# A change to a kernel

A Trainium2 kernel in raw Bass. Each change is traced through the code before it is run; then its result is given, and at the end why.

## The inputs

From the reference program:

~~~python
kernel_name = 'mk_decoder_postln_d1_seqx_r4_e4b050'
~~~

The reference program's inputs, by name, type and shape:

~~~text
x: float32 [16, 128, 256]
ctx_1024: float32 [16, 128, 256]
L0_attn_Wq: float32 [256, 1024]
L0_attn_Wkv: float32 [256, 2048]
L0_attn_Wo: float32 [1024, 256]
L0_attn_bo: float32 [256]
L0_xattn_igate_kernel: float32 [768, 4]
L0_xattn_igate_bias: float32 [4]
L0_xattn_fgate_kernel: float32 [768, 4]
L0_xattn_fgate_bias: float32 [4]
L0_xattn_rms_scale: float32 [64]
L0_ffn_gamma: float32 [256]
L0_ffn_beta: float32 [256]
L0_ffn_Wr: float32 [256, 8]
L0_ffn_br: float32 [8]
L0_ffn_W1: float32 [8, 256, 1024]
L0_ffn_b1: float32 [8, 1024]
L0_ffn_W2: float32 [8, 1024, 256]
L0_ffn_b2: float32 [8, 256]
~~~

## The kernel

This version passes the check below. Parts that the changes do not touch are left out, as marked.

~~~python
from contextlib import ExitStack
import concourse.bass as bass
from concourse import mybir
F32 = mybir.dt.float32
F32R = mybir.dt.float32r
I32 = mybir.dt.int32
U32 = mybir.dt.uint32
ALU = mybir.AluOpType
ACT = mybir.ActivationFunctionType
AX = mybir.AxisListType
P = 128
LN_EPS = 1e-5
# ... lines 13 to 16 left out
        self.eng, self.sem, self.base, self.k = eng, sem, 0, 0
    def start(self, base):
        self.base, self.k = base, 0
    def link(self, ins):
        self.k += 1
        ins.then_inc(self.sem, 1)
        self.eng.wait_ge(self.sem, self.base + self.k)
def decoder_layer(nc, x, ctx, wq, wkv, wo, bo, ig_w, ig_b, fg_w, fg_b, rms, gamma, beta,
                  wr, br, w1, b1, w2, b2, out):
    B, S, D = x.shape
    INNER = wq.shape[1]
    HD = 64
    NH = INNER // HD
    KC = D // P
# ... lines 31 to 35 left out
    E, _, F = w1.shape
    FC = F // P
    QUADS = B // 4
# ... lines 39 to 44 left out
    with es:
        def sb(name, shape, dt=F32):
            return es.enter_context(nc.sbuf_tensor(name, shape, dt))
        def sem(name):
            return es.enter_context(nc.semaphore(name))
        ident = sb("ident", [P, P])
        xres = sb("xres", [P, B, D])
        neghalf = sb("neghalf", [P, 16])
# ... lines 53 to 79 left out
        wq_hi, wkv_hi, wo_hi = (
# ... lines 81 to 83 left out
        wq_raw = arena3[:, 0:KC * INNER].rearrange("p (c n) -> p c n", c=KC)
        wo_raw = arena3[:, KC * INNER:KC * INNER + IC * D].rearrange("p (c n) -> p c n", c=IC)
        wk_raw = work[:, 0:KC * INNER].rearrange("p (c n) -> p c n", c=KC)
        wv_raw = norms[:, 0:KC * INNER].rearrange("p (c n) -> p c n", c=KC)
# ... lines 88 to 126 left out
        hot, of_hot = (carve(work, 4 * E).rearrange("p (k b e) -> p k b e", k=2, e=E) for _ in range(2))
        top, tot, inv = (carve(work, 2) for _ in range(3))
        best = carve(work, 4).rearrange("p (k b) -> p k b", k=2)
        wide = carve(work, E * N_TILES)
        tile_f, first_f = (carve(work, N_TILES) for _ in range(2))
        n1, tiles_e, ends, apart = (carve(work, E) for _ in range(4))
# ... lines 133 to 136 left out
        ysb = [carve(work, D) for _ in range(DEPTH)]
        off[0] = 2048
        xg = [carve(work, D) for _ in range(DEPTH)]
        off[0] = 0
        hid = [carve(arena3, F) for _ in range(2)]
        off[0] = 0
        y_all = carve(arena2, 2 * B * D).rearrange("p (k b d) -> p k b d", k=2, b=B)
        off[0] = 0
        yz, b2_sb, dterm = [carve(w_raw, D)[0:E, :] for _ in range(3)]
        ctx_aug = sb("ctx_aug", [P, 2, 2, KC, AUG])
        GR = 36
        gw = sb("gw", [P, 3 * KC, GR])
        gws = sb("gws", [P, KC, GR])
# ... lines 150 to 153 left out
        rms_rep = sb("rms_rep", [P, HD])
        wgt = sb("wgt", [P, B, E])
# ... lines 156 to 162 left out
        mv2 = sb("mv2", [P, 2, 2])
        var2 = sb("var2", [P, 4])
# ... lines 165 to 174 stand in the diff
        tri = sb("tri", [P, P])
        ones = sb("ones", [P, P])
# ... lines 177 to 180 left out
        chosen_sum = sb("chosen_sum", [P, B + 1, E])
# ... lines 182 to 184 left out
        idx = sb("idx", [P, 2, B])
        row_f = sb("row_f", [P, 2, B])
        y_row = sb("y_row", [P, 2, B], U32)
        share, part_of = (sb(name, [P, 2, B]) for name in ("share", "part_of"))
# ... lines 189 to 192 left out
        own_row = sb("own_row", [P, 2 * B])
# ... lines 194 to 197 left out
        wgtT = carve(norms, B * S)[0:E, :]
        gmax_dram = nc.dram_tensor("gmax_dram", [PAIRS, XH, 2 * S], F32, kind="Internal").ap()
        xg_dram = nc.dram_tensor("xg_dram", [N_ROWS, D], F32, kind="Internal").ap()
        y_dram = nc.dram_tensor("y_dram", [N_TILES * P, D], F32, kind="Internal").ap()
# ... lines 202 to 208 left out
        banks = es.enter_context(nc.psum_tensor("bank", [P, 8 * 512], F32))
        bank = [banks[:, 512 * i:512 * (i + 1)] for i in range(8)]
        ps_ring = [*bank[0:6], bank[7]]
        ps_score = banks[:, 2 * 512:4 * 512]
        ps_pT = banks[:, 4 * 512:6 * 512]
        ps_oT = bank[6]
        ps_wo = bank[7]
        wgt_banks = (bank[0], bank[1], bank[2], bank[7])
# ... lines 217 to 230 stand in the diff
        ring_free = [sem(f"ring_free{k}") for k in range(7)]
        scores_done = sem("scores_done")
# ... lines 233 to 254 left out
        small_loaded = sem("small_loaded")
        gws_ready = sem("gws_ready")
        rms_ready = sem("rms_ready")
# ... lines 258 to 269 left out
        gamma_loaded = sem("gamma_loaded")
# ... lines 271 to 274 left out
        var4_ready = sem("var4_ready")
        rstd4_ready = sem("rstd4_ready")
# ... lines 277 to 286 left out
        w_loaded = [sem(f"w{k + 1}_loaded") for k in range(2)]
# ... lines 288 to 296 left out
        hid_biased = sem("hid_biased")
        hidT_done = sem("hidT_done")
# ... lines 299 to 304 stand in the diff
        y_copied = sem("y_copied")
        z_gathered = sem("z_gathered")
# ... lines 307 to 310 left out
        wgtT_done = sem("wgtT_done")
        wgtT_copied = sem("wgtT_copied")
        part_done = sem("part_done")
        part_read = sem("part_read")
        out_ready = sem("out_ready")
        consts_ready = sem("consts_ready")
        tri_ready = sem("tri_ready")
        xg_loaded = [sem(f"xg_loaded{k}") for k in range(DEPTH)]
        y_stored = [sem(f"y_stored{k}") for k in range(DEPTH)]
        gathered = [sem(f"gathered{k}") for k in range(PAIRS)]
# ... lines 321 to 326 stand in the diff
                return [(kind, p, *a)] if 0 <= p < PAIRS else []
            if s == 0:
# ... lines 329 to 340 left out
        DRAIN = [("w", Z, 1, 0), ("C", Z), ("w", Z, 1, 1), ("N", A), ("T", Y), ("L", A), ("X", Z), ("U", Y, 0), ("G", Z),
                 ("R", A), ("U", Y, 1), ("T", Z), ("B", Z), ("S", Z), ("U", Z, 0), ("U", Z, 1), ("N", Y), ("L", Y),
# ... lines 343 to 345 left out
        FIRST = [("x", 0), ("q", 0, 0), ("k", 0, 0), ("q", 0, 1), ("k", 0, 1), ("v", 0, 0, 0)]
        ordinal, place, uses = {}, {}, [0] * 7
        for at_end, units in ((False, FIRST + [un for i in range(PAIRS) for s in range(STEPS) for part in fillers(i, s)
# ... lines 349 to 361 left out
        def ring(un):
            return [ps_ring[k] for k, _ in place[un]]
# ... lines 364 to 367 left out
                eng.wait_ge(ring_free[k], n + 1)
        block = es.enter_context(nc.Block())
# ... lines 370 to 379 stand in the diff
            for k in range(2):
                for b in range(2):
# ... lines 382 to 384 left out
            for w, b, r, to in ((ig_w, ig_b, 0, ib), (fg_w, fg_b, 32, fb)):
                sp.dma_start(gw[:, :, r:r + XH], w.rearrange("(c p) n -> p c n", p=P)).then_inc(small_loaded, 16)
                sp.dma_start(to[:, :], b[:, None]).then_inc(small_loaded, 16)
            sp.dma_start(wr_sb[:, :, :], wr.rearrange("(c p) n -> p c n", p=P)).then_inc(small_loaded, 16)
            sp.dma_start(br_rep[:, :], br[None, :].broadcast_to([P, E])).then_inc(small_loaded, 16)
            sp.dma_start(rms_rep[:, :], rms[None, :].broadcast_to([P, HD])).then_inc(small_loaded, 16)
            sp.dma_start(gamma_rep, gamma[None, :].broadcast_to([P, D])).then_inc(gamma_loaded, 16)
            sp.dma_start(beta_rep, beta[None, :].broadcast_to([P, D])).then_inc(gamma_loaded, 16)
# ... lines 393 to 438 left out
            sp.wait_ge(scattered, 16 * 2 * B)
# ... lines 440 to 449 left out
                for z in range(DEPTH):
                    slots(DEPTH * t + z, z, True)
            for j in range(LOOPED, N_TILES):
                slots(j, j % DEPTH, j + DEPTH < N_TILES)
            for q in range(QUADS):
                sp.wait_ge(out_ready, 2 * q + 2)
                sp.dma_start(out[4 * q:4 * q + 4].rearrange("b s d -> s b d"), xres[:, 4 * q:4 * q + 4, :])\
                    .then_inc(stored, 16)
            sp.wait_ge(stored, 16 * QUADS)
        @block.gpsimd
        def _(pool):
            pool.memset(ident[:, :], 0.0).then_inc(ident_ready, 1)
            pool.memset(gw[:, :, :], 0.0).then_inc(gw_cleared, 1)
            for at in (0, P + 1):
                pool.memset(ctx_aug[:, :, :, :, at:at + 1], 1.0).then_inc(aug_ready, 1)
            pool.memset(neghalf[:, :], -0.5).then_inc(ident_ready, 1)
            pool.memset(zeros[:, :], 0.0).then_inc(zeros_ready, 1)
            pool.wait_ge(ident_ready, 2)
            pool.affine_select(out=ident[:, :], in_=ident[:, :], compare_op=ALU.not_equal, fill=1.0,
# ... lines 469 to 472 left out
            pool.tensor_tensor(wo_lo[:, :, :], wo_raw, wo_hi.bitcast(F32), ALU.subtract).then_inc(wo_split, 1)
            pool.wait_ge(wo_split, 1)
            for to, n, step_, base in ((em8, E, 1, -E), (first_row, E, REGION, 1), (iotile, N_TILES, 1, 0),
                                       (iorow, N_TILES, P, 0)):
                pool.iota(to[:, :], [[step_, n]], base=base, channel_multiplier=0,
                          allow_small_or_imprecise_dtypes=True).then_inc(consts_ready, 1)
            pool.memset(chosen_sum[:, 0, :], 0.0).then_inc(consts_ready, 1)
# ... lines 480 to 482 left out
            pool.affine_select(out=tri[:, :], in_=tri[:, :], compare_op=ALU.is_gt, fill=0.0, base=0, pattern=[[1, P]],
# ... lines 484 to 498 left out
            def rest_of_second():
# ... lines 500 to 502 left out
                pool.tensor_tensor(both[:, :, 1, :], w_raw[:, KC * F:2 * KC * F].rearrange("p (g n) -> p g n", n=D),
                                   both[:, :, 0, :].bitcast(F32), ALU.subtract).then_inc(w_split, 1)
# ... lines 505 to 507 left out
            def split(e, part):
                n = (512, D)[part]
                half = slice(part * W_WORDS, (part + 1) * W_WORDS)
                both = w_ring[:, e % RING, half].rearrange("p (g k n) -> p g k n", k=2, n=n)
                raw = w_raw[:, part * KC * F:(part + 1) * KC * F].rearrange("p (g n) -> p g n", n=n)
                pool.wait_ge(w_loaded[part], 16 * e + 16)
                pool.tensor_copy(both[:, :, 0, :], raw).then_inc(w_rounded, 1)
                pool.wait_ge(w_rounded, 2 * e + part + 1)
                pool.tensor_tensor(both[:, :, 1, :], raw, both[:, :, 0, :].bitcast(F32), ALU.subtract)\
# ... lines 517 to 520 left out
            def rstd_of_pair(p):
                pool.wait_ge(var_ready, p + 1)
                pool.tensor_tensor(rstd[:, :], ve[:, :], neghalf[:, 0:2], ALU.pow).then_inc(rstd_ready, 1)
            def mask(p, b):
                pool.wait_ge(decay_done, 2 * p + b + 1)
                pool.affine_select(out=dec[:, b, :, :], in_=dec[:, b, :, :], compare_op=ALU.is_ge, fill=0.0, base=0,
                                   pattern=[[0, XH], [1, S]], channel_multiplier=-1).then_inc(masked, 1)
            def head_norm(p):
                pool.wait_ge(sumsq_ready, p + 1)
                pool.tensor_tensor(rsq[:, :], ssq[:, :], neghalf[:, 0:8], ALU.pow).then_inc(rsq_ready, 1)
            def both_norms(p):
                pool.wait_ge(var2_ready, p + 1)
                pool.tensor_tensor(rstd2[:, :], var2[:, :], neghalf[:, 0:4], ALU.pow).then_inc(rstd2_ready, 1)
            def scale_xn(p):
                xn2 = xn_all[:, 2 * p:2 * p + 2, :]
                pool.wait_ge(xn_normed, p + 1)
                pool.tensor_tensor(xn2, xn2, gamma_rep.unsqueeze(1).broadcast_to([P, 2, D]), ALU.mult)\
                    .then_inc(xn_scaled, 1)
                pool.wait_ge(xn_scaled, p + 1)
                pool.tensor_tensor(xn2, xn2, beta_rep.unsqueeze(1).broadcast_to([P, 2, D]), ALU.add)\
# ... lines 541 to 547 stand in the diff
                pool.wait_ge(slot_ready, p + 1)
                for b in range(2 * p, 2 * p + 2):
# ... lines 550 to 553 left out
            pool.wait_ge(gamma_loaded, 32)
# ... lines 555 to 597 left out
            for e in range(RING, E):
                pool.wait_ge(y_done, pool.value_load(tile_end[0:1, e - RING:e - RING + 1], min_val=1, max_val=N_TILES))
                pool.sem_inc(pool_seen, 1)
# ... lines 601 to 609 stand in the diff
                pool.sem_inc(pool_seen, 1)
            pool.indirect_dma_start(yz, None, y_dram, bass.IndirectOffsetOnAxis(ap=zslot[:, 0:1], axis=0))\
                .then_inc(z_gathered, 16)
            def gather(k, b, landed):
                pool.indirect_dma_start(y_all[:, k, b, :], None, y_dram,
# ... lines 615 to 635 stand in the diff
                rstd_of(q)
        @block.tensor
        def _(pe):
# ... lines 639 to 642 left out
            def unit(un):
                kind, p, *a = un
                dst = ring(un)[0]
                if kind == "x":
                    pe.wait_ge(xs_loaded, 16 * (p + 1))
                    for c in range(KC):
                        for b in range(2):
                            last = pe.transpose(dst[:, (2 * c + b) * P:(2 * c + b + 1) * P], xs[:, b, c * P:(c + 1) * P],
                                                ident[:, :])
                elif kind in "qk":
# ... lines 653 to 660 stand in the diff
                        for c in range(KC):
                            last = three(dst[:, j * 2 * S:(j + 1) * 2 * S], hi[:, c, n], lo[:, c, n],
# ... lines 663 to 670 stand in the diff
                                     c == 0, c == KC - 1)
                elif kind in "XC":
                    if kind == "X":
# ... lines 674 to 676 left out
                    for c in range(KC):
                        for b in range(2):
                            src = xres[:, 2 * p + b, c * P:(c + 1) * P] if kind == "X" else \
                                ctx_aug[:, p % 2, b, c, 1:P + 1]
                            last = pe.transpose(dst[:, (2 * c + b) * P:(2 * c + b + 1) * P], src, ident[:, :])
                elif kind == "G":
                    pe.wait_ge(gws_ready, 1)
# ... lines 684 to 687 left out
                    for c in range(KC):
                        pe.matmul(dst[0:GR, 0:2 * S], gw[:, c, :], x1T[p % 2][:, c, :], start=c == 0, stop=False)
                    for c in range(KC):
                        last = pe.matmul(dst[0:GR, 0:2 * S], gws[:, c, :], ctxT[p % 2][:, c, :], start=False,
                                         stop=c == KC - 1)
                elif kind == "S":
                    pe.wait_ge(em_ready, p + 1)
                    for k, rows in enumerate((gdiff, cum)):
                        for b in range(2):
                            at = (2 * k + b) * XH
                            last = pe.transpose(dst[:, at:at + XH], rows[:, b * S:(b + 1) * S], ident[0:XH, 0:XH])
                elif kind == "T":
# ... lines 700 to 722 left out
                elif kind == "N":
                    pe.wait_ge(xn_ready, p + 1)
                    for c in range(KC):
                        for b in range(2):
                            last = pe.transpose(dst[:, (2 * c + b) * P:(2 * c + b + 1) * P],
                                                xn_all[:, 2 * p + b, c * P:(c + 1) * P], ident[:, :])
                elif kind == "L":
# ... lines 730 to 736 left out
                else:
# ... lines 738 to 743 left out
                    if p == PAIRS - 1:
                        last = pe.matmul(dst[:, 2 * E:3 * E], ones[:, :], chosen_sum[:, B, :], start=True, stop=True)
                last.then_inc(proj_done, 1)
            def scores(n):
# ... lines 748 to 753 left out
                for h in range(4):
                    ch = 4 * half + h
                    for odd in range(2):
                        r = HD * odd
                        last = pe.matmul(ps_score[:, (4 * odd + h) * S:(4 * odd + h + 1) * S],
                                         qT[r:r + HD, ch, b * S:(b + 1) * S],
# ... lines 760 to 765 stand in the diff
                if half == 0 and b == 0:
                    for un in (("G", i - 1), ("R", i - 3)):
# ... lines 768 to 774 left out
            def run(part):
                for un in part:
                    if un[0] == "w":
                        out_proj(*un[1:])
                    else:
                        for k, n in place[un]:
                            if n > 0:
                                pe.wait_ge(ring_free[k], n)
                        unit(un)
            def weights_transposed(n):
# ... lines 785 to 789 left out
                for h in range(8):
                    last = pe.transpose(ps_pT[:, h * S:(h + 1) * S], probs[:, n % 2, h * S:(h + 1) * S], ident[:, :])
                last.then_inc(pT_done, 1)
            def weighted_sums(n):
# ... lines 794 to 798 left out
                for h in range(4):
                    for odd in range(2):
                        head = 8 * half + 2 * h + odd
                        last = pe.matmul(ps_oT[HD * odd:HD * (odd + 1), h * S:(h + 1) * S],
# ... lines 803 to 812 stand in the diff
                    before, after = fillers(i, s)
                    if n + 1 < STEPS * PAIRS:
                        scores(n + 1)
                    run(before)
# ... lines 817 to 825 stand in the diff
                fill(pauses.get(un, 0))
                run([un])
            fill(55)
            def slot_transposes(j, z):
                pe.wait_ge(xg_loaded[z], 4 * (j - z) + 16)
                for c in range(KC):
                    last = pe.transpose(bank[0][:, c * P:(c + 1) * P], xg[z][:, c * P:(c + 1) * P], ident[:, :])
                last.then_inc(xgT_done, 1)
            def hidden(j, par, half, e):
# ... lines 835 to 841 left out
                for c in range(KC):
                    f = 2 * (c * F + half * 512)
                    hi, lo = w_ring[:, z, f:f + 512], w_ring[:, z, f + 512:f + 1024]
                    pe.matmul(bank[1 + half][:, :], xgT_hi[:, par, c, :], hi, start=c == 0, stop=False)
                    pe.matmul(bank[1 + half][:, :], xgT_hi[:, par, c, :], lo, start=False, stop=False)
                    last = pe.matmul(bank[1 + half][:, :], xgT_lo[:, par, c, :], hi, start=False, stop=c == KC - 1)
                last.then_inc(hid_done, 1)
            def hidden_transposes(j, par):
                for half in range(2):
                    pe.wait_ge(hid_biased, 2 * j + half + 1)
                    for c in range(4):
                        f = (4 * half + c) * P
                        last = pe.transpose(bank[3 + half][:, c * P:(c + 1) * P], hid[par][:, f:f + P], ident[:, :])
# ... lines 855 to 857 left out
            def expert_out(j, par, e, look):
                z = e % RING
                y = bank[5 + par]
# ... lines 861 to 910 left out
            pe.wait_ge(wgtT_copied, QUADS)
            pe.wait_ge(c_ready, 1)
            pe.matmul(bank[2][0:E, 0:D], ones[0:E, 0:E], dterm, start=True, stop=True).then_inc(csum_done, 1)
# ... lines 914 to 919 left out
        def _(act):
            nc.scalar.preload_act_table_set("natural_log_exp_and_others")
            def copy_unit(un):
# ... lines 923 to 926 left out
                if kind == "x":
                    nc.scalar.copy(xT_hi[p % 2][:, :, :], src.rearrange("p (c t) -> p c t", c=KC)).then_inc(x_rounded, 1)
                elif kind in "qk":
                    o = (qT if kind == "q" else kT)[:, 2 * a[0]:2 * a[0] + 2, :]
                    i_ = src[:, :].rearrange("p (c t) -> p c t", c=2)
                    if kind == "q":
                        nc.scalar.activation(o, i_, ACT.Copy, scale=SCALE).then_inc(freed, 1)
                    else:
                        nc.scalar.copy(o, i_).then_inc(freed, 1)
                elif kind == "v":
                    nc.scalar.copy(v_sb[:, a[0], 512 * a[1]:512 * (a[1] + 1)], src[:, :]).then_inc(freed, 1)
# ... lines 938 to 940 left out
                elif kind == "S":
                    nc.scalar.copy(gtok[:, p % 2, :], src[:, 0:4 * XH]).then_inc(freed, 1)
# ... lines 943 to 953 left out
            def exponentials(n, odd):
                if odd == 0:
                    act.wait_ge(max_ready, n + 1)
                for h in range(4 * odd, 4 * odd + 4):
                    last = nc.scalar.activation(probs[:, n % 2, h * S:(h + 1) * S], ps_score[:, h * S:(h + 1) * S],
                                                ACT.Exp, bias=negmx[:, n % 2, h:h + 1],
# ... lines 960 to 962 left out
            def soft_gates(p):
                act.wait_ge(gates_read, p + 1)
                nc.scalar.activation(softp, gmax, ACT.Abs, bias=fb[:, 0:1]).then_inc(abs_done, 1)
                act.wait_ge(abs_done, p + 1)
                nc.scalar.activation(softp, softp, ACT.Exp, scale=-1.0).then_inc(expf_done, 1)
                act.wait_ge(expf_done, p + 1)
                nc.scalar.activation(softp, softp, ACT.Ln, bias=1.0).then_inc(lnf_done, 1)
            def exp_of_m(p):
                act.wait_ge(m_ready, p + 1)
                nc.scalar.activation(cum, cum, ACT.Exp, scale=-1.0).then_inc(em_ready, 1)
# ... lines 973 to 975 left out
            def decays(p, b):
# ... lines 977 to 979 left out
                else:
                    done(act, ("B", p))
                for h in range(XH):
                    at = b * XH + h
                    maxima = dec[:, b, h, :] if p < Z else \
                        ring(("B", p))[h // 2][:, (h % 2 * 2 + b) * S:(h % 2 * 2 + b + 1) * S]
                    last = nc.scalar.activation(dec[:, b, h, :], maxima, ACT.Exp, bias=gtok[:, p % 2, at:at + 1],
                                                scale=-1.0)
                last.then_inc(decay_done, 1)
            def round_early(e, part):
                n = (512, D)[part]
                both = w_ring[:, e, part * W_WORDS:(part + 1) * W_WORDS].rearrange("p (g k n) -> p g k n", k=2, n=n)
# ... lines 992 to 1003 stand in the diff
            for i in range(PAIRS):
                for s in range(STEPS):
# ... lines 1006 to 1022 left out
                    nc.scalar.copy(pT, ps_pT).then_inc(pT_copied, 1)
# ... lines 1024 to 1030 left out
                    nc.scalar.copy(oT_hi[:, b, 4 * half:4 * half + 4, :],
# ... lines 1032 to 1035 left out
            act.wait_ge(wo_done, B)
# ... lines 1037 to 1048 left out
            act.sem_inc(ring_free[place[("B", Z)][0][0]], 1)
            act.sem_inc(ring_free[place[("B", Z)][1][0]], 1)
# ... lines 1051 to 1058 left out
            def round_xg(j, par):
                act.wait_ge(xgT_done, j + 1)
                nc.scalar.copy(xgT_hi[:, par, :, :], bank[0][:, 0:KC * P].rearrange("p (c t) -> p c t", c=KC))\
                    .then_inc(xgT_rounded, 1)
            def relu(j, par):
                for half in range(2):
                    act.wait_ge(hidT_done, 2 * j + half + 1)
                    nc.scalar.activation(hidT_hi[:, par, 4 * half:4 * half + 4, :],
                                         bank[3 + half][:, :].rearrange("p (c t) -> p c t", c=4), ACT.Relu)\
                        .then_inc(hidT_rounded, 1)
            act.wait_ge(scattered, 16 * 2 * B)
# ... lines 1070 to 1079 left out
            for g in range(QUADS):
                act.wait_ge(wgtT_done, g + 1)
# ... lines 1082 to 1090 stand in the diff
            chain = Chain(dve, dve_step)
            chain.start(0)
            def maxima(n):
# ... lines 1094 to 1096 left out
            def weights_of(n):
# ... lines 1098 to 1100 left out
                nc.vector.tensor_tensor(p, p, rinv[:, n % 2, :].unsqueeze(2).broadcast_to([P, 8, S]), ALU.mult)\
                    .then_inc(probs_ready, 1)
            def rest_x(p):
                dve.wait_ge(x_rounded, p + 1)
                un = ("x", p)
                dve.tensor_tensor(xT_lo[p % 2][:, :, :], ring(un)[0].rearrange("p (c t) -> p c t", c=KC),
                                  xT_hi[p % 2][:, :, :].bitcast(F32), ALU.subtract).then_inc(ring_free[place[un][0][0]], 1)
            def rest_o(n):
                half, b = step(n % STEPS)
                dve.wait_ge(oT_rounded, n + 1)
                hi, lo = (t[:, b, 4 * half:4 * half + 4, :] for t in (oT_hi, oT_lo))
                dve.tensor_tensor(lo, ps_oT.rearrange("p (c t) -> p c t", c=4), hi.bitcast(F32), ALU.subtract)\
# ... lines 1113 to 1116 left out
            def moments(i):
                dve.wait_ge(wo_read, 2 * i + 2)
                for b in range(2):
                    last = nc.vector.tensor_tensor(yln[:, b, :], yln[:, b, :], xres[:, 2 * i + b, :], ALU.add)
# ... lines 1121 to 1124 left out
                for b in range(2):
                    last = nc.vector.bn_aggr(mv[:, b, :], stats[:, b, :])
                chain.link(last)
                nc.vector.tensor_scalar(ve[:, :], mv[:, :, 1], LN_EPS, None, ALU.add).then_inc(var_ready, 1)
# ... lines 1129 to 1181 left out
            def add_heads(p):
# ... lines 1183 to 1200 left out
                dve.tensor_scalar(var2[:, 2:4], rboth[:, :], LN_EPS, None, ALU.add).then_inc(var2_ready, 1)
# ... lines 1202 to 1223 left out
            def logits_in(p):
# ... lines 1225 to 1230 left out
                dve.tensor_tensor(logit, logit, over_e(top), ALU.subtract).then_inc(route_exp_in, 1)
# ... lines 1232 to 1237 left out
            def pick(p, k):
# ... lines 1239 to 1241 left out
                chain.link(dve.tensor_tensor(is_top, is_top, over_b(em8[:, :]), ALU.mult))
                chain.link(dve.tensor_reduce(idx[:, k, pair], is_top, AX.X, ALU.min))
                chain.link(dve.tensor_tensor(hot[:, k, :, :], over_b(em8[:, :]), over_e(idx[:, k, pair]), ALU.is_equal))
            def second_choice(p):
                pair = slice(2 * p, 2 * p + 2)
# ... lines 1247 to 1253 left out
                chain.link(dve.tensor_tensor(score[:, :, pair], best, inv.unsqueeze(1).broadcast_to([P, 2, 2]), ALU.mult))
                chain.link(dve.tensor_tensor(of_hot, hot, score[:, :, pair].unsqueeze(3).broadcast_to([P, 2, 2, E]),
                                             ALU.mult))
# ... lines 1257 to 1260 left out
            def find_slots(p):
# ... lines 1262 to 1268 left out
                chain.link(dve.tensor_tensor(of_hot, hot, rank.unsqueeze(1).broadcast_to([P, 2, 2, E]), ALU.mult))
                pair = slice(2 * p, 2 * p + 2)
                chain.link(dve.tensor_reduce(row_f[:, :, pair], of_hot, AX.X, ALU.add))
                dve.tensor_copy(slot[:, :, pair], row_f[:, :, pair]).then_inc(slot_ready, 1)
            def rest_early(e, part):
# ... lines 1274 to 1276 left out
                dve.tensor_tensor(both[:, :, 1, :], w_raw[:, part * KC * F:(part + 1) * KC * F]
                                  .rearrange("p (g n) -> p g n", n=n), both[:, :, 0, :].bitcast(F32), ALU.subtract)\
                    .then_inc(w_split, 1)
# ... lines 1280 to 1299 stand in the diff
                    if n > 0:
                        rest_o(n - 1)
# ... lines 1302 to 1328 left out
                    if s == 1 and i >= 1:
                        read_gates(i - 1)
# ... lines 1331 to 1337 stand in the diff
            moments(Z)
            normalise(Z)
# ... lines 1340 to 1373 left out
            chain.link(dve.tensor_scalar(apart, tiles_e, -float(P), float(REGION), ALU.mult, ALU.add))
# ... lines 1375 to 1410 left out
            def bias(j, par, e, half):
# ... lines 1412 to 1422 left out
            dve.wait_ge(scattered, 16 * 2 * B)
            for z in range(DEPTH):
                dve.sem_inc(y_stored[z], 16)
            def rest_xg(j, par):
                dve.wait_ge(xgT_rounded, j + 1)
                dve.tensor_tensor(xgT_lo[:, par, :, :], bank[0][:, 0:KC * P].rearrange("p (c t) -> p c t", c=KC),
                                  xgT_hi[:, par, :, :].bitcast(F32), ALU.subtract).then_inc(xgT_split, 1)
            def rest_hidden(j, par):
                for half in range(2):
                    dve.wait_ge(hidT_rounded, 2 * j + half + 1)
                    hi = hidT_hi[:, par, 4 * half:4 * half + 4, :].rearrange("p c t -> p (c t)")
                    lo = hidT_lo[:, par, 4 * half:4 * half + 4, :].rearrange("p c t -> p (c t)")
                    dve.scalar_tensor_tensor(lo, bank[3 + half][:, :], 0.0, hi.bitcast(F32), ALU.max, ALU.subtract)\
                        .then_inc(hidT_split, 1)
            def tile(j, z, ahead):
                par = z % 2
                if ahead >= 1:
                    e = expert_of(j + 1)
                    bias(j + 1, 1 - par, e, 0)
                rest_hidden(j, par)
                if ahead >= 1:
                    bias(j + 1, 1 - par, e, 1)
# ... lines 1445 to 1449 left out
            for half in range(2):
                bias(0, 0, e0, half)
# ... lines 1452 to 1461 left out
            chain.link(dve.tensor_tensor(b2_sb, b2_sb, dterm, ALU.subtract))
            dve.tensor_tensor(yz, b2_sb, bank[2][0:E, 0:D], ALU.add).then_inc(dterm_ready, 1)
            def constants_in(b):
# ... lines 1465 to 1476 stand in the diff
                    dve.wait_ge(part_read, b + 1)
# ... lines 1478 to 1494 stand in the diff
_OUTS = [((16, 128, 256), 'float32')]
def kernel(**inputs):
# ... lines 1497 to 1502 left out
    for name in _INS:
        a = _np.ascontiguousarray(inputs[name])
        arrays[f"in_{name}_dram"] = a
        args.append(nc.dram_tensor(f"in_{name}_dram", a.shape, _mybir.dt.from_np(a.dtype), kind="ExternalInput").ap())
    for i, (shape, dtype) in enumerate(_OUTS):
        dt = _mybir.dt.from_np(_np.dtype(dtype))
        args.append(nc.dram_tensor(f"out_{i}_dram", shape, dt, kind="ExternalOutput").ap())
# ... lines 1510 to 1513 left out
~~~

## The check

Each version is built for the chip and then run in the instruction-level simulator with its race detector on. The run must end, and the outputs must be finite and agree with the reference within bounds. A version can fail by a data race, a semaphore race, a deadlock, NaN or inf, wrong values, a read of memory that it has not written, or a refusal by the build. The simulator fills memory that was never written with NaN and refuses most reads of bytes that still belong to an earlier tile.

## Change 1, to the kernel above

~~~diff
--- before.py
+++ after.py
@@ -165,10 +165,8 @@
         rstd2 = sb("rstd2", [P, 4])
         rboth = sb("rboth", [P, 2])
         stats4 = sb("stats4", [P, 4, 6])
-        mv4 = sb("mv4", [P, 4, 2])
-        ve4 = sb("ve4", [P, 4])
-        rstd4 = sb("rstd4", [P, 4])
-        shift4 = sb("shift4", [P, 4])
+        mv4 = [sb(f"mv4_{k}", [P, 4, 2]) for k in range(2)]
+        ve4, rstd4, shift4 = ([sb(f"{name}_{k}", [P, 4]) for k in range(2)] for name in ("ve4", "rstd4", "shift4"))
         score = sb("score", [P, 2, B])
         slot = sb("slot", [P, 2, B], U32)
         zeros = sb("zeros", [P, D])
@@ -217,14 +215,12 @@
         ident_ready = sem("ident_ready")
         x_loaded = sem("x_loaded")
         xs_loaded = sem("xs_loaded")
-        wq_loaded = sem("wq_loaded")
+        wqkv_loaded = [[sem(f"w{kind}{half}_loaded") for kind in "qkv"] for half in range(2)]
         attn_rounded = sem("attn_rounded")
         attn_split = sem("attn_split")
         wo_rounded = sem("wo_rounded")
         wo_split = sem("wo_split")
         x_rounded = sem("x_rounded")
-        wk_loaded = sem("wk_loaded")
-        wv_loaded = sem("wv_loaded")
         wo_loaded = sem("wo_loaded")
         bo_loaded = sem("bo_loaded")
         proj_done = sem("proj_done")
@@ -299,6 +295,7 @@
         y_done = sem("y_done")
         y_rows_ready = sem("y_rows_ready")
         low_gathered = [sem(f"low_gathered{k}") for k in range(4)]
+        first_gathered = sem("first_gathered")
         low_weighed = sem("low_weighed")
         low_added = sem("low_added")
         input_doubled = sem("input_doubled")
@@ -321,6 +318,7 @@
         shift_ready = sem("shift_ready")
         ZERO_ROWS = N_ROWS // P // (E + 1)
         LOOPED = N_TILES - 12
+        BY_DVE = 6
         assert LOOPED % DEPTH == 0
         def fillers(i, s):
             def of(kind, p, *a):
@@ -370,10 +368,12 @@
         @block.sync
         def _(sp):
             sp.dma_start(xs[:, :, :], x[0:2].rearrange("b s d -> s b d")).then_inc(xs_loaded, 16)
-            sp.dma_start(wq_raw, wq.rearrange("(c p) n -> p c n", p=P)).then_inc(wq_loaded, 16)
+            wq_v = wq.rearrange("(c p) n -> p c n", p=P)
             wkv_v = wkv.rearrange("(c p) n -> p c n", p=P)
-            sp.dma_start(wk_raw, wkv_v[:, :, 0:INNER]).then_inc(wk_loaded, 16)
-            sp.dma_start(wv_raw, wkv_v[:, :, INNER:]).then_inc(wv_loaded, 16)
+            for half in range(2):
+                n = slice(half * 512, (half + 1) * 512)
+                for k, (raw, w) in enumerate(((wq_raw, wq_v), (wk_raw, wkv_v[:, :, 0:INNER]), (wv_raw, wkv_v[:, :, INNER:]))):
+                    sp.dma_start(raw[:, :, n], w[:, :, n]).then_inc(wqkv_loaded[half][k], 16)
             sp.dma_start(wo_raw, wo.rearrange("(c p) n -> p c n", p=P)).then_inc(wo_loaded, 16)
             sp.dma_start(bo_rep[:, :], bo[None, :].broadcast_to([P, D])).then_inc(bo_loaded, 16)
             sp.dma_start(xres[:, :, :], x.rearrange("b s d -> s b d")).then_inc(x_loaded, 16)
@@ -541,7 +541,7 @@
                     .then_inc(xn_ready, 1)
             def rstd_of(n):
                 pool.wait_ge(var4_ready, n + 1)
-                pool.tensor_tensor(rstd4[:, :], ve4[:, :], neghalf[:, 0:4], ALU.pow).then_inc(rstd4_ready, 1)
+                pool.tensor_tensor(rstd4[n % 2][:, :], ve4[n % 2][:, :], neghalf[:, 0:4], ALU.pow).then_inc(rstd4_ready, 1)
             def scatter(p):
                 if p == 0:
                     pool.wait_ge(zeros_stored, 16 * (E + 1))
@@ -601,9 +601,10 @@
                 load_bias(e)
                 for part in range(2):
                     split(e, part)
+                if e == E - 3:
+                    pool.tensor_tensor(xres[:, :, :], xres[:, :, :], xres[:, :, :], ALU.add).then_inc(input_doubled, 1)
             pool.wait_ge(w_split, 2 * E)
             pool.dma_start(b2_sb, b2).then_inc(b2_loaded, 16)
-            pool.tensor_tensor(xres[:, :, :], xres[:, :, :], xres[:, :, :], ALU.add).then_inc(input_doubled, 1)
             for z in range(DEPTH):
                 pool.wait_ge(y_stored[z], pool.value_load(stored_by[0:1, z:z + 1], min_val=16,
                                                           max_val=16 * (N_TILES // DEPTH + 1)))
@@ -615,21 +616,21 @@
                                         bass.IndirectOffsetOnAxis(ap=y_row[:, k, b:b + 1], axis=0)).then_inc(landed, 16)
             def add_low(b):
                 low = y_all[:, 0, b, :]
-                pool.wait_ge(low_gathered[b % 4], 16 * (b // 4 + 1))
+                pool.wait_ge(low_gathered[b % 4], 16 * ((b - BY_DVE) // 4 + 1))
                 pool.tensor_tensor(low, low, share[:, 0, b:b + 1].broadcast_to([P, D]), ALU.mult).then_inc(low_weighed, 1)
-                pool.wait_ge(low_weighed, b + 1)
+                pool.wait_ge(low_weighed, b - BY_DVE + 1)
                 pool.tensor_tensor(low, low, xres[:, b, :], ALU.add).then_inc(low_added, 1)
             pool.wait_ge(input_doubled, 1)
             for b in range(B):
-                gather(0, b, low_gathered[b % 4])
-                if b >= 2:
+                gather(0, b, first_gathered if b < BY_DVE else low_gathered[b % 4])
+                if b >= BY_DVE + 2:
                     add_low(b - 2)
             for b in range(B - 2, B):
                 add_low(b)
             for z in range(DEPTH):
                 pool.wait_ge(y_stored[z], 16 * (N_TILES // DEPTH + 1))
             for b in range(B):
-                if b % 4 == 0 and b >= 8:
+                if b % 4 == 1 and b >= 8:
                     rstd_of(b // 4 - 2)
                 gather(1, b, gathered[b // 2])
             for q in range(2, QUADS):
@@ -653,8 +654,8 @@
                     g, = a
                     if g == 0:
                         read(pe, ("x", p))
-                    if p == 0 and g == 0:
-                        pe.wait_ge(attn_split, "qk".index(kind) + 1)
+                    if p == 0 and g % 2 == 0:
+                        pe.wait_ge(attn_split, 3 * (g // 2) + "qk".index(kind) + 1)
                     hi, lo = (wq_hi, wq_lo) if kind == "q" else (wkv_hi, wkv_lo)
                     for j in range(2):
                         n = slice((2 * g + j) * P, (2 * g + j + 1) * P)
@@ -663,8 +664,8 @@
                                          xT_hi[p % 2][:, c, :], xT_lo[p % 2][:, c, :], c == 0, c == KC - 1)
                 elif kind == "v":
                     b, half = a
-                    if p == 0 and b + half == 0:
-                        pe.wait_ge(attn_split, 3)
+                    if p == 0:
+                        pe.wait_ge(attn_split, 3 * half + 3)
                     t, n = slice(b * S, (b + 1) * S), slice(INNER + half * 512, INNER + (half + 1) * 512)
                     for c in range(KC):
                         last = three(dst[:, :], xT_hi[p % 2][:, c, t], xT_lo[p % 2][:, c, t], wkv_hi[:, c, n], wkv_lo[:, c, n],
@@ -760,6 +761,8 @@
                                          kT[r:r + HD, ch, b * S:(b + 1) * S], start=True, stop=True)
                 last.then_inc(scores_done, 1)
             def out_proj(i, b, half):
+                if i + b + half == 0:
+                    pe.wait_ge(wo_split, 1)
                 pe.wait_ge(oT_split, i * STEPS + 2 * half + b + 1)
                 if half == 0 and 2 * i + b > 0:
                     pe.wait_ge(wo_read, 2 * i + b)
@@ -803,10 +806,15 @@
                                          v_sb[:, b, head * HD:(head + 1) * HD],
                                          pT[:, (4 * odd + h) * S:(4 * odd + h + 1) * S], start=True, stop=True)
                 last.then_inc(oT_done, 1)
+            def fill(n):
+                for _ in range(n):
+                    pe.matmul(bank[6][:, 0:P], ident[:, :], ident[:, :], start=True, stop=True)
             pe.wait_ge(ident_ready, 3)
-            run(FIRST)
+            fill(4)
+            run(FIRST[0:1])
+            fill(8)
+            run(FIRST[1:])
             scores(0)
-            pe.wait_ge(wo_split, 1)
             for i in range(PAIRS):
                 for s in range(STEPS):
                     n = STEPS * i + s
@@ -817,9 +825,6 @@
                     weights_transposed(n)
                     run(after)
                     weighted_sums(n)
-            def fill(n):
-                for _ in range(n):
-                    pe.matmul(bank[6][:, 0:P], ident[:, :], ident[:, :], start=True, stop=True)
             pauses = {("N", A): 10, ("T", Y): 4, ("L", A): 6, ("R", A): 3, ("U", Z, 0): 22, ("R", Y): 20, ("N", Z): 34,
                       ("R", Z): 20}
             for un in DRAIN:
@@ -992,12 +997,14 @@
                 act.wait_ge(w_loaded[part], 16 * e + 16)
                 nc.scalar.copy(both[:, :, 0, :], w_raw[:, part * KC * F:(part + 1) * KC * F]
                                .rearrange("p (g n) -> p g n", n=n)).then_inc(w_rounded, 1)
-            rounds = {("q", 0, 0): [(wq_loaded, wq_hi, wq_raw), (wk_loaded, wkv_hi[:, :, 0:INNER], wk_raw)],
-                      ("k", 0, 0): [(wv_loaded, wkv_hi[:, :, INNER:], wv_raw)]}
+            attn_w = ((wq_hi, wq_raw), (wkv_hi[:, :, 0:INNER], wk_raw), (wkv_hi[:, :, INNER:], wv_raw))
+            rounds = {("q", 0, 0): [(0, 0), (0, 1), (0, 2)], ("k", 0, 0): [(1, 0)], ("q", 0, 1): [(1, 1)],
+                      ("k", 0, 1): [(1, 2)]}
             for un in FIRST:
-                for loaded, hi, raw in rounds.get(un, []):
-                    act.wait_ge(loaded, 16)
-                    nc.scalar.copy(hi, raw).then_inc(attn_rounded, 1)
+                for part, k in rounds.get(un, []):
+                    n = slice(part * 512, (part + 1) * 512)
+                    act.wait_ge(wqkv_loaded[part][k], 16)
+                    nc.scalar.copy(attn_w[k][0][:, :, n], attn_w[k][1][:, :, n]).then_inc(attn_rounded, 1)
                 copy_unit(un)
             for odd in range(2):
                 exponentials(0, odd)
@@ -1082,9 +1089,9 @@
                 nc.scalar.copy(wgtT[:, 4 * g * S:4 * (g + 1) * S], wgt_banks[g][0:E, :]).then_inc(wgtT_copied, 1)
             for q in range(QUADS):
                 act.wait_ge(shift_ready, q + 1)
-                for b in range(1, 4):
+                for b in range(1 if q < QUADS - 1 else 2, 4):
                     last = nc.scalar.activation(xres[:, 4 * q + b, :], y_all[:, 0, 4 * q + b, :], ACT.Identity,
-                                                bias=shift4[:, b:b + 1], scale=rstd4[:, b:b + 1])
+                                                bias=shift4[q % 2][:, b:b + 1], scale=rstd4[q % 2][:, b:b + 1])
                 last.then_inc(out_ready, 1)
         @block.vector
         def _(dve):
@@ -1280,20 +1287,23 @@
             attn_w = ((wq_hi, wq_lo[:, :, :], wq_raw), (wkv_hi[:, :, 0:INNER], wkv_lo[:, :, 0:INNER], wk_raw),
                       (wkv_hi[:, :, INNER:], wkv_lo[:, :, INNER:], wv_raw))
             rest_x(0)
-            for k, (hi, lo, raw) in enumerate(attn_w):
-                dve.wait_ge(attn_rounded, k + 1)
-                dve.tensor_tensor(lo, raw, hi.bitcast(F32), ALU.subtract).then_inc(attn_split, 1)
+            for part in range(2):
+                n = slice(part * 512, (part + 1) * 512)
+                for k, (hi, lo, raw) in enumerate(attn_w):
+                    dve.wait_ge(attn_rounded, 3 * part + k + 1)
+                    dve.tensor_tensor(lo[:, :, n], raw[:, :, n], hi[:, :, n].bitcast(F32), ALU.subtract)\
+                        .then_inc(attn_split, 1)
             maxima(0)
             weights_of(0)
-            dve.wait_ge(bo_loaded, 16)
-            dve.wait_ge(x_loaded, 16)
-            dve.wait_ge(small_loaded, 16 * 7)
-            dve.tensor_tensor(gws[:, :, :], gw[:, KC:2 * KC, :], gw[:, 2 * KC:3 * KC, :], ALU.add)\
-                .then_inc(gws_ready, 1)
-            dve.tensor_scalar(rms_rep[:, :], rms_rep[:, :], 1.0, None, ALU.add).then_inc(rms_ready, 1)
-            dve.wait_ge(rms_ready, 1)
-            dve.wait_ge(consts_ready, 5)
-            dve.wait_ge(gamma_loaded, 32)
+            def second_attention_starts():
+                dve.wait_ge(x_loaded, 16)
+                dve.wait_ge(small_loaded, 16 * 7)
+                dve.tensor_tensor(gws[:, :, :], gw[:, KC:2 * KC, :], gw[:, 2 * KC:3 * KC, :], ALU.add)\
+                    .then_inc(gws_ready, 1)
+                dve.tensor_scalar(rms_rep[:, :], rms_rep[:, :], 1.0, None, ALU.add).then_inc(rms_ready, 1)
+                dve.wait_ge(rms_ready, 1)
+                dve.wait_ge(consts_ready, 5)
+                dve.wait_ge(gamma_loaded, 32)
             for i in range(PAIRS):
                 for s in range(STEPS):
                     n = STEPS * i + s
@@ -1331,7 +1341,11 @@
                     if s == 2 and i >= 2:
                         head_sums(i - 2)
                     if s == 3:
+                        if i == 0:
+                            dve.wait_ge(bo_loaded, 16)
                         read_wo(i, 0)
+                        if i == 0:
+                            second_attention_starts()
             rest_o(STEPS * PAIRS - 1)
             both_norms(A)
             read_wo(Z, 1)
@@ -1465,12 +1479,24 @@
                 at = (3, 4, 5, 6, 0, 1, 2, 7)[b % 8] * 512 + b // 8 * D
                 dve.wait_ge(part_done, b + 1)
                 dve.tensor_tensor(y_all[:, 0, b, :], y_all[:, 0, b, :], banks[:, at:at + D], ALU.add).then_inc(part_read, 1)
-            dve.wait_ge(low_added, B)
+            def normalise_out(q):
+                dve.wait_ge(rstd4_ready, q + 1)
+                k = q % 2
+                dve.scalar_tensor_tensor(shift4[k][:, :], mv4[k][:, :, 0], -1.0, rstd4[k][:, :], ALU.mult, ALU.mult)\
+                    .then_inc(shift_ready, 1)
+                for b in range(1 if q < QUADS - 1 else 2):
+                    last = dve.tensor_scalar(xres[:, 4 * q + b, :], y_all[:, 0, 4 * q + b, :], mv4[k][:, b, 0:1],
+                                             rstd4[k][:, b:b + 1], ALU.subtract, ALU.mult)
+                last.then_inc(out_ready, 1)
+            dve.wait_ge(input_doubled, 1)
+            dve.wait_ge(first_gathered, 16 * BY_DVE)
+            for b in range(BY_DVE):
+                last = dve.scalar_tensor_tensor(y_all[:, 0, b, :], y_all[:, 0, b, :], share[:, 0, b:b + 1], xres[:, b, :],
+                                                ALU.mult, ALU.add)
+            chain.link(last)
             for b in range(4):
                 constants_in(b)
             for q in range(QUADS):
-                if q:
-                    dve.wait_ge(out_ready, 2 * q)
                 for b in range(4 * q, 4 * q + 4):
                     z = y_all[:, 0, b, :]
                     dve.wait_ge(gathered[b // 2], 16 * 2)
@@ -1478,17 +1504,19 @@
                     chain.link(dve.scalar_tensor_tensor(z, y_all[:, 1, b, :], share[:, 1, b:b + 1], z, ALU.mult, ALU.add))
                     last = dve.bn_stats(stats4[:, b % 4, :], z)
                     if b + 4 < B:
+                        if b + 4 >= BY_DVE:
+                            dve.wait_ge(low_added, b + 5 - BY_DVE)
                         constants_in(b + 4)
+                    if q and b % 4 == 1:
+                        normalise_out(q - 1)
                 chain.link(last)
                 for b in range(4):
-                    last = dve.bn_aggr(mv4[:, b, :], stats4[:, b, :])
+                    last = dve.bn_aggr(mv4[q % 2][:, b, :], stats4[:, b, :])
                 chain.link(last)
-                dve.tensor_scalar(ve4[:, :], mv4[:, :, 1], LN_EPS, None, ALU.add).then_inc(var4_ready, 1)
-                dve.wait_ge(rstd4_ready, q + 1)
-                dve.scalar_tensor_tensor(shift4[:, :], mv4[:, :, 0], -1.0, rstd4[:, :], ALU.mult, ALU.mult)\
-                    .then_inc(shift_ready, 1)
-                dve.tensor_scalar(xres[:, 4 * q, :], y_all[:, 0, 4 * q, :], mv4[:, 0, 0:1], rstd4[:, 0:1],
-                                  ALU.subtract, ALU.mult).then_inc(out_ready, 1)
+                if q > 1:
+                    dve.wait_ge(out_ready, 2 * (q - 1))
+                dve.tensor_scalar(ve4[q % 2][:, :], mv4[q % 2][:, :, 1], LN_EPS, None, ALU.add).then_inc(var4_ready, 1)
+            normalise_out(QUADS - 1)
 _INS = ['x', 'ctx_1024', 'L0_attn_Wq', 'L0_attn_Wkv', 'L0_attn_Wo', 'L0_attn_bo', 'L0_xattn_igate_kernel',
         'L0_xattn_igate_bias', 'L0_xattn_fgate_kernel', 'L0_xattn_fgate_bias', 'L0_xattn_rms_scale',
         'L0_ffn_gamma', 'L0_ffn_beta', 'L0_ffn_Wr', 'L0_ffn_br', 'L0_ffn_W1', 'L0_ffn_b1', 'L0_ffn_W2', 'L0_ffn_b2']
~~~

### Trace

1. Hunks in order.
- mv4, ve4, rstd4 and shift4 become pairs indexed by q % 2.
- wq/wk/wv_loaded become six semaphores, `wqkv_loaded[half][kind]`; first_gathered and BY_DVE = 6 are added.
- SP loads the attention weights as six half-width DMAs.
- rstd_of(n) uses index n % 2.
- The doubling of xres moves to trip e == E - 3.
- Pool's add_low covers only b >= 6, with new counts; rstd_of moves from b % 4 == 0 to b % 4 == 1.
- PE waits on attn_split by halves, and the wo_split wait moves into out_proj. fill is defined earlier and used around FIRST.
- ACT rounds six pieces; its output loop takes b = 1..3, or 2..3 for the last quad.
- DVE splits six pieces, delays several start waits, lowers rows 0..5 itself, and defers each quad's normalising into the next quad. Its old `wait_ge(out_ready, 2 * q)` goes, and `wait_ge(out_ready, 2 * (q - 1))` comes before var4_ready for q > 1.

2. Do the weight halves match? SP issues q0, k0, v0, q1, k1, v1, each on its own semaphore reaching 16. ACT rounds three pieces before copying ("q",0,0), then q1, k1, v1 before the next three copies, so attn_rounded goes 1..6 in that order. DVE waits `3 * part + k + 1`, giving 1,2,3,4,5,6. PE waits 1 for q g=0, 2 for k g=0, 4 for q g=2 and 5 for k g=2. Columns (2g+j)*128 for g = 0,1 are 0..511, and g = 2 begins at 512. v waits 3 or 6. Every count matches its columns. ACT's copy of q00 needs only split 1, which needs only rounding 1, so no cycle arises.

3. Do the early fills touch anything live? They write bank[6] columns 0..127 from ident, after `pe.wait_ge(ident_ready, 3)`. ps_ring omits bank 6, and its first reader is rest_o(0), which waits for oT_rounded after weighted_sums(0). That matmul follows the fills on PE, and matmuls complete in order. Harmless.

4. The wo_split wait: the first out_proj is (0,0,0) if the schedule follows step order, and `if i + b + half == 0` covers it. Later ones follow on the same queue. The filler table is partly left out, but the wait for wo_read at `half == 0 and 2 * i + b > 0` indicates the same order.

5. DVE's delayed start: bo_loaded is waited for before read_wo(0, 0), and gws, rms and the x/gamma/consts waits follow it. PE's G(0) runs at i = 1, after `gws_ready`. moments(0) needs read_wo(0, 1), which is later. Nothing printed reads those buffers sooner; lines 1302-1328 are left out.

6. Low gathers. Rows 0..5 put 96 on first_gathered, and DVE waits `16 * BY_DVE` = 96, the full total. Rows 6,7,8,9 use semaphores 2,3,0,1 with count 16. Row 10 uses semaphore 2 with (10-6)//4+1 = 2, so 32. gather(10) is issued after add_low(7) at b = 9, so row 6's 16 had already been waited for. low_weighed goes 1..10. The additions are rows 6..13 in the loop for b = 8..15, then 14 and 15.
DVE before constants_in(6) waits low_added 1, and before row 15 waits 10. These agree with ten increments.

7. xres. The doubling is incremented once and waited for by Pool and DVE. Trip E - 3 must lie in range(RING, E); RING is not printed. The attention reads of xres precede routing. DVE's own reads of rows 0..5 come before its output writes. Row b >= 6 is read by Pool before low_added, which DVE has waited for before that quad's statistics. ACT's writes follow shift_ready. These are closed.

8. Does Pool's second gather loop deadlock? rstd_of(0) stands before gather(1, 9), rstd_of(1) before gather(1, 13). Quad 0 on DVE needs gathers 0..3. Quad 1 needs 4..7 and rstd4_ready 1 at b = 5, supplied at Pool's b = 9. Quad 2's b = 9 wants rstd4_ready 2, from Pool's b = 13, which needs var4_ready 2 from the end of quad 1. gathered[4] is complete with gather 9, issued before that. No cycle.

9. Now out_ready, which has two producers: ACT once per quad after its last activation, DVE once per quad in normalise_out. SP waits `2 * q + 2` and then stores rows 4q..4q+3. SP's first wait is 2. Which increments can meet it? DVE increments for quad 0 inside quad 1 at b = 5, and for quad 1 inside quad 2 at b = 9. Between those two, what did DVE wait for? gathered, part_read, part_done, low_added, chain links, rstd4_ready 2. At the end of quad 1 the test `if q > 1` is false, so there is no out_ready wait. The first such wait is at the end of quad 2, after b = 9.

10. Could another engine carry ACT's quad 0 into DVE's second increment? rstd4_ready 2 comes from Pool, which waited var4_ready 2 from DVE. gathered comes from Pool, and the printed Pool loop waits for nothing of ACT's output. part_done comes from PE; part of that loop is left out, but its ACT dependency shown is wgtT_copied, which stands before ACT's output loop. So DVE's increments 0 and 1 can make out_ready 2 while ACT's quad 0 activations are unfinished. SP would then read xres rows 1..3 as ACT writes them.

11. Does the new wait close its own purpose? At q = 2 DVE waits for 2, but it has already issued two increments itself. It can pass with ACT's quad 0 still reading rstd4[0] and shift4[0]; then var4_ready 3 lets Pool's rstd_of(2) overwrite rstd4[0], and normalise_out(2) overwrites shift4[0]. At q = 3 DVE waits for 4 having issued three, so one ACT increment suffices where two are needed. The removed `wait_ge(out_ready, 2 * q)` formerly kept the rounds apart. The flaw stands in both SP and DVE.

12. Would it show as wrong values? ACT's three 256-column activations are short beside DVE's four rows of work, so timing normally has ACT finish first. Numbers would likely be right; the ordering is still not established, and a detector that asks which increments can meet a wait would find it. All else traced closes. Forecast: a semaphore race on out_ready, with the data race on xres or rstd4 as the alternative report.

Verdict before the run: it fails with a semaphore race (chance of passing: 12 in 100).

### Result

The version failed with a semaphore race.

~~~text
SemaphoreRace: DVE (I-10754) increments semaphore 214:out_ready from 2 to 3 and is not ordered after SP (I-521)'s wait for it >= 2, which can be met by Activation (I-8503) (incremented it to 2) and also by this update: on hardware the wait may pass after either.
~~~

## Trying a fix

Steps 9 to 11 found it: DVE (I-10754) takes `out_ready` from 2 to 3 unordered against SP's (I-521) wait for 2 and Activation's (I-8503) increment. `normalise_out(q)` must first wait for `2 * q`; the late `2 * (q - 1)` wait moves there, also guarding `rstd4` and `shift4`.

~~~diff
--- before.py
+++ after.py
@@ -1481,4 +1481,6 @@
                 dve.tensor_tensor(y_all[:, 0, b, :], y_all[:, 0, b, :], banks[:, at:at + D], ALU.add).then_inc(part_read, 1)
             def normalise_out(q):
+                if q:
+                    dve.wait_ge(out_ready, 2 * q)
                 dve.wait_ge(rstd4_ready, q + 1)
                 k = q % 2
@@ -1514,6 +1516,4 @@
                     last = dve.bn_aggr(mv4[q % 2][:, b, :], stats4[:, b, :])
                 chain.link(last)
-                if q > 1:
-                    dve.wait_ge(out_ready, 2 * (q - 1))
                 dve.tensor_scalar(ve4[q % 2][:, :], mv4[q % 2][:, :, 1], LN_EPS, None, ALU.add).then_inc(var4_ready, 1)
             normalise_out(QUADS - 1)
~~~

At the wait DVE has made q increments and ACT, held by `shift_ready`, at most q, so 2q means both finished every earlier quad. All later increments follow that wait, which orders them after those that SP counted. Buffer reuse two quads later is covered too. No cycle arises, since ACT's quad q - 1 needs only `shift_ready` q. The remaining risk is a second fault near the end that the first one hid. Chance of passing: 90 in 100.

The patched version passed the check.

The run confirms that `wait_ge(out_ready, 2 * q)` in `normalise_out` cures the race in the simulator; the patched version was not run on a chip. The deferred normalising and paired buffers stay. DVE's normalising of quad q now waits for ACT's quad q - 1, while the paired buffers alone need quad q - 2; the shared counter is what needs the stronger wait. Separate counters for ACT and DVE would avoid that. Neither hunk was tested alone.

## Why change 1 failed

Among increments of 1, as here, one that a `wait_ge` did not count is safe only if it is ordered after the wait, or after the increments that the wait counted. On a semaphore with two producers, a count then proves both are done only if neither can add an increment of a later round before both have added those that the count is meant to cover. Before the change, `if q:` with `dve.wait_ge(out_ready, 2 * q)` ensured that.

A chip can be harmed too: the Trainium skill's architecture overview says the engines run in parallel and synchronise only through semaphores, so a slow ACT would let SP store rows 1 to 3 of quad 0 unfinished (not run).

The trace in hindsight. Step 9 decided it, by asking which increments can meet SP's wait, and step 10 found no printed path through Pool or PE that would supply the missing order.

Step 11 recounts correctly. The message did not report its weakness in the reuse of `rstd4` and `shift4`. The patched version lacks it, because DVE passes the moved wait before Pool can overwrite the `rstd4` buffer that ACT read, and before DVE itself overwrites the `shift4` one.

Step 3's "its first reader is rest_o(0)" is likely wrong: `rest_o` waits for `oT_rounded`, which suggests that ACT's copy into `oT_hi` reads the bank earlier. That copy's source is left out, and the step's conclusion stands.

Steps 4, 5, 7 and 10 rest partly on left-out lines. The patched version keeps the parts that steps 4, 5 and 7 trace, and its pass supports them for the simulator.

To carry over. When a change moves, weakens or removes a wait on a semaphore that two or more engines increment, count for each waiter how many increments each engine can make before it. If the sum can reach the threshold while an increment that the wait is meant to cover is still missing, the wait no longer proves that its engine finished.
